# A change to a kernel

A Trainium2 kernel in raw Bass. Each change is traced through the code before it is run; then its result is given, and at the end why.

## The inputs

From the reference program:

~~~python
kernel_name = 'mk_early_fusion_d1_tok_img4096_r4_9c5c8c'
~~~

The reference program's inputs, by name, type and shape:

~~~text
x: float32 [16, 128, 64, 2]
txt: float32 [16, 77, 1024]
L0_tok_log_dt: float32 [128]
L0_tok_B: float32 [128, 64, 2]
L0_tok_inv_A_real: float32 [128, 64]
L0_tok_A_imag: float32 [128, 64]
L0_attn_Wqkv: float32 [1024, 1088]
L0_attn_Wo: float32 [1024, 1024]
L0_ffn_base_W: float32 [1024, 1024]
L0_ffn_base_b: float32 [1024]
L0_ffn_router_W: float32 [15, 1024]
L0_ffn_router_b: float32 [15]
L0_ffn_A: float32 [8, 16, 1024]
L0_ffn_B: float32 [8, 1024, 16]
L0_ffn_expert_map: int32 [15]
~~~

## The kernel

This version passes the check below. Parts that the changes do not touch are left out, as marked.

~~~python
import math
from contextlib import ExitStack
import numpy as np
import concourse.bass as bass
from concourse import mybir
F32, F32R, I32 = mybir.dt.float32, mybir.dt.float32r, mybir.dt.int32
ALU, ACT, AX = mybir.AluOpType, mybir.ActivationFunctionType, mybir.AxisListType
SEQS, CH, STATES = 16, 128, 64
TXT, DM = 77, 1024
S = CH + TXT
TOK = SEQS * S
HEADS, HD = 32, 32
# ... lines 13 to 24 left out
SLOTS = 9
BANKS = 3
GH = 8
UNITS = 8
TILES = [(0, 0, CH), (0, CH, TXT), (1, 0, CH), (1, CH, TXT)]
# ... lines 30 to 36 left out
NEWTON = 3
# ... lines 38 to 54 left out
    def wait(self, apart=False):
# ... lines 56 to 66 left out
RSQRT_LINKS = 1 + 3 * NEWTON
# ... lines 68 to 75 left out
def rsqrt_newton(nc, link, y, v, t):
    for k in range(RSQRT_LINKS):
        link(rsqrt_step(nc, k, y, v, t))
def exp_exact(nc, link, y, x, n, r):
    v = nc.vector
    link(v.tensor_scalar(n, x, 1.0 / math.log(2.0), ROUND, ALU.mult, ALU.add))
    link(v.tensor_scalar(n, n, ROUND, None, ALU.subtract))
    link(v.scalar_tensor_tensor(out=r, in0=n, scalar=-0.693359375, in1=x, op0=ALU.mult, op1=ALU.add))
    link(v.scalar_tensor_tensor(out=r, in0=n, scalar=0.693359375 - math.log(2.0), in1=r, op0=ALU.mult, op1=ALU.add))
    link(v.tensor_scalar(y, r, 1.0 / 5040, None, ALU.mult))
    for k in (6, 5, 4, 3, 2, 1):
        link(v.scalar_tensor_tensor(out=y, in0=y, scalar=1.0 / math.factorial(k), in1=r, op0=ALU.add, op1=ALU.mult))
    link(v.tensor_scalar(n.bitcast(I32), n, 2.0 ** 23, 127 * 2.0 ** 23, ALU.mult, ALU.add))
    link(v.scalar_tensor_tensor(out=y, in0=y, scalar=1.0, in1=n, op0=ALU.add, op1=ALU.mult))
def mixer_block(nc, ctx, io, W):
    def sb(name, shape, dt=F32):
        return ctx.enter_context(nc.sbuf_tensor(name, shape, dt))
    def sem(name):
        return ctx.enter_context(nc.semaphore(name))
# ... lines 95 to 99 left out
    turn_b, mag_b = (W["ht"][:, 2 * i:2 * i + 2, :].rearrange("p s d -> p (s d)").rearrange("p (h b) -> p h b", h=HCH) for i in range(2))
# ... lines 101 to 109 left out
    chain, mag_ready = sem("mix_dve_chain"), sem("mag_ready")
# ... lines 111 to 137 left out
    with nc.Block() as block:
        @block.sync
        def _(sp):
# ... lines 141 to 150 left out
            for step in range(MIX_STEPS):
# ... lines 152 to 159 left out
                if step == FINE:
                    sp.wait_ge(q_ready, Q_PARTS)
                    for c in range(2):
                        sp.dma_start(W["ht"][0:TXT, 2 * c + 1, :], io["txt"][c]).then_inc(W["h_loaded"][2 * c + 1], 16)
# ... lines 164 to 168 left out
            for c in range(2):
                sp.dma_start(W["ht"][0:CH, 2 * c, :], io["h_dram"][c * S:c * S + CH, :]).then_inc(W["h_loaded"][2 * c], 16)
# ... lines 171 to 225 left out
        def _(dve):
            one = Chain(dve, chain)
# ... lines 228 to 237 left out
            v.scalar_tensor_tensor(out=F_D, in0=F_D, scalar=ROUND, in1=TURNS, op0=ALU.subtract, op1=ALU.subtract).then_inc(ph_ready, 1)
# ... lines 239 to 241 left out
            for i in (1, 2):
                link(v.tensor_scalar(tab[:, i], tab[:, 0], phase[:, 2 * i:2 * i + 1], ROUND, ALU.add, ALU.add))
                v.scalar_tensor_tensor(out=tab[:, i], in0=tab[:, i], scalar=ROUND, in1=tab[:, 0], op0=ALU.subtract, op1=ALU.subtract).then_inc(ph_ready, 1)
            dve.wait_ge(re_ready, 1)
            v.tensor_tensor(tab[:, 3], RE.unsqueeze(2).to_broadcast((128, CH, AH)), ab, ALU.mult).then_inc(ph_ready, 1)
            def lo_piece(k):
                dve.wait_ge(w_hi, k + 1)
                v.tensor_tensor(piece(W["wq_lo"], k), piece(W["wq_lo"], k).bitcast(F32), piece(W["wq_hi"], k).bitcast(F32), ALU.subtract).then_inc(w_lo, 1)
            def fraction(step, link):
# ... lines 251 to 259 left out
                v.scalar_tensor_tensor(out=q, in0=q, scalar=ROUND, in1=turn_b[:], op0=ALU.subtract, op1=ALU.subtract).then_inc(frac_ready, 1)
# ... lines 261 to 281 left out
            link(v.tensor_tensor(TH, TH, T4, ALU.subtract))
# ... lines 283 to 288 left out
            free(v.tensor_tensor(DRE, T0, T1, ALU.subtract))
            link(v.tensor_tensor(DIM_, TH, T4, ALU.add))
            def tables(part, link, free):
# ... lines 292 to 301 left out
                free(v.tensor_tensor(G1[:, hs], ta, tc, ALU.subtract))
                v.scalar_tensor_tensor(out=G2[:, hs], in0=td, scalar=-1.0, in1=te, op0=ALU.mult, op1=ALU.subtract).then_inc(tab_ready, 1)
# ... lines 304 to 329 left out
            for c in range(2):
                dve.wait_ge(W["h_loaded"][2 * c + 1], 16)
                x = W["ht"][0:TXT, 2 * c + 1, :]
# ... lines 333 to 336 left out
            for k in range(RSQRT_LINKS):
                link(rsqrt_step(nc, k, rs[0:TXT], ve[0:TXT], rt[0:TXT]))
            for c in range(2):
                x = W["ht"][0:TXT, 2 * c + 1, :]
                v.tensor_scalar(x, x, mvt[0:TXT, c, 0:1], rs[0:TXT, c:c + 1], ALU.subtract, ALU.mult).then_inc(txt_done, 1)
# ... lines 342 to 360 left out
def attention_block(nc, ctx, io, W):
    def sb(name, shape, dt=F32):
        return ctx.enter_context(nc.sbuf_tensor(name, shape, dt))
    def pb(name, shape):
        return ctx.enter_context(nc.psum_tensor(name, shape, F32))
    def sem(name):
        return ctx.enter_context(nc.semaphore(name))
# ... lines 368 to 370 left out
    ht = W["ht"]
    stats, mv = sb("stats", [128, 4, 2, 6]), sb("mv", [128, 4, 2])
    rstd, rtmp, veps = sb("rstd", [128, 4]), sb("rtmp", [128, 4]), sb("veps", [128, 4])
# ... lines 374 to 393 left out
    chain = sem("att_dve_chain")
    xn_ready = sem("xn_ready")
# ... lines 396 to 405 left out
    rows_ready = sem("rows_ready")
# ... lines 407 to 412 left out
    Q_SLOT = [MAIN.index(("q", k)) for k in range(KC)]
    KV_SLOT = MAIN.index("kv")
# ... lines 415 to 419 left out
    def ln_chunk(slot, i, after):
        at = (slot - LN_SLOT) % SLOTS * GH + i - after
        return LN_AT.index(at) if at in LN_AT else None
# ... lines 423 to 431 left out
    def att_unit(slot, lag):
        for back in range(2):
            if slot + back * SLOTS - lag in SCORE_SLOT:
                return back, SCORE_SLOT.index(slot + back * SLOTS - lag)
# ... lines 436 to 440 left out
    def wo_piece(last, slot, i, after=0):
        turn = GH * slot + i - after + (GH * SLOTS if last is None else 0)
        return SPLIT_AT.index(turn) if last in (True, None) and turn in SPLIT_AT else None
# ... lines 444 to 447 left out
    def out_half(slot, i, after=0):
        at = GH * slot + i - OUT_FROM - after
# ... lines 450 to 455 left out
    def wo_stage(n):
        return ht[:, n % WO_RING, :].rearrange("p (k m) -> p k m", k=KC)
# ... lines 458 to 466 left out
        for slot in range(SLOTS):
# ... lines 468 to 476 left out
    with nc.Block() as block:
        @block.sync
        def _(sp):
            def load_h(p, s):
                c, t0, n = TILES[s]
                r0 = p * PT + (c * S + t0)
                sp.dma_start(ht[0:n, s, :], io["h_dram"][bass.ds(r0, n), :]).then_inc(h_loaded[s], 16)
# ... lines 484 to 506 left out
            def load_res(t):
                sp.dma_start(ht[:, RES_SLOT[t], :], io["h_dram"][t * 128:(t + 1) * 128, :]).then_inc(res_loaded[t], 16)
            def store_res(t):
                sp.wait_ge(half_read, 2 * t + 2)
                sp.dma_start(io["h_dram"][t * 128:(t + 1) * 128, :], ht[:, RES_SLOT[t], :]).then_inc(res_stored, 16)
# ... lines 512 to 561 left out
        def _(pe):
            def scores(p, j, i):
                g, b = j // 2, j % 2
                if i == 0:
# ... lines 566 to 569 left out
                    if isinstance(p, int) and p + j == 0:
                        pe.wait_ge(rows_ready, 3)
# ... lines 572 to 577 left out
            def turn(p, j, i):
# ... lines 579 to 605 left out
            def turn_ln(p, i):
                banks = banks_of(p)
                if i == 0:
                    pe.wait_ge(xn_ready, 4 * p + 4)
# ... lines 610 to 613 left out
                for s, (c, t0, n) in enumerate(TILES):
                    at = c * S + t0
                    last = nc.tensor.transpose(pr[banks[i]][:, at:at + n], ht[0:n, s, i * 128:(i + 1) * 128], ident[0:n, 0:n])
# ... lines 617 to 659 left out
                                            start=(k == 0 and m == 0), stop=(k == KC - 1 and m == 2))
                if k == KC - 1:
                    last.then_inc(half_done, 1)
            def body(p, first, last):
                for slot, main, sj, tj, aj in slots(p, first, last):
                    for i in range(GH):
                        if sj is not None:
                            scores(*sj, i)
                        turning = tj if i >= 4 else aj
                        if turning is not None:
                            turn(*turning, (i + 4) % GH)
                        if main is not None:
                            main_step(p, slot, main, i)
                        if last is None and out_half(slot, i)[0] is not None:
                            out_step(*out_half(slot, i))
                        chunk, pair = ln_chunk(slot, i, 0), ln_pair(p, slot, first, last)
                        if chunk is not None and pair is not None:
                            turn_ln(pair, chunk)
                        if i == 6 and aj is not None:
                            values(*aj)
            pe.wait_ge(const_ready, 1)
            for i in range(KC):
                turn_ln(0, i)
            visit(body)()
        @block.scalar
        def _(act):
            def exp_head(p, j, i):
                act.wait_ge(scores_biased, 64 * p + 8 * j + i + 1)
                for t, (rows, cols) in enumerate(((slice(0, CH), slice(0, CH)), (slice(0, TXT), slice(CH, CH + S)))):
                    at = (rows, j % 2, i // 4, t, slice(i % 4, i % 4 + 1))
                    last = nc.scalar.activation(P[rows, j % 2, i, cols], P[rows, j % 2, i, cols], ACT.Exp, scale=-1.0,
                                                bias=nmax[at], accum_out=den[at])
                last.then_inc(exp_done, 1)
            def a_hi(t):
                act.wait_ge(ta_loaded[t], 16)
                if t >= 2:
                    act.wait_ge(half_done, 2 * (t - 1))
                nc.scalar.activation(aT[t % 2][0], W["at"][:, t % 2], ACT.Copy).then_inc(ta_hi, 1)
            def hi_ln(p, i):
                act.wait_ge(ln_turned, KC * p + i + 1)
                nc.scalar.activation(xT[0][:, i, :], pr[banks_of(p)[i]][:, 0:PT], ACT.Copy).then_inc(ln_hi, 1)
            def hi_part(p, slot):
                what, src = MAIN[slot], pr[MAIN_BANK[slot]]
                act.wait_ge(main_done, SLOTS * p + slot + 1)
                if what == "kv":
                    wait_count(act, scores_done, 64 * p)
                    if isinstance(p, int) and p == 0:
                        act.wait_ge(rows_ready, 2)
                    for v in range(2):
                        nc.scalar.activation(Ks[0:96, v, :, 0:S], src[0:96, 0:PT].rearrange("p (b t) -> p b t", b=2), ACT.Copy)
                    nc.scalar.activation(vT[96:128, :], src[96:128, 0:PT], ACT.Copy).then_inc(main_hi, 1)
                else:
                    k = what[1]
                    wait_count(act, q_stacked[k % 2], 16 * STACKS * (4 * p + k // 2))
                    nc.scalar.activation(q_hi[:, k % 2, :], src[:, 0:PT], ACT.Copy, scale=-SCALE).then_inc(main_hi, 1)
            def body(p, first, last):
                for slot, main, sj, tj, aj in slots(p, first, last):
                    for i in range(GH):
                        if i == 0 and slot == 0 and not first:
                            hi_part(p - 1, SLOTS - 1)
                        if i == 0 and slot >= 1 and main is not None:
                            hi_part(p, slot - 1)
                        chunk, pair = ln_chunk(slot, i, 1), ln_pair(p, slot, first, last)
                        if chunk is not None and pair is not None:
                            hi_ln(pair, chunk)
                        if sj is not None:
                            exp_head(*sj, i)
                        k = wo_piece(last, slot, i)
                        if k is not None:
                            act.wait_ge(wo_loaded[k // 2], 16)
                            nc.scalar.activation(half_of(part_of(W["wq_hi"], k // 2), k % 2), half_of(wo_stage(k // 2), k % 2),
                                                 ACT.Copy).then_inc(wo_hi, 1)
                        if last is None and GH * slot + i in A_HI_AT:
                            a_hi(A_HI_AT.index(GH * slot + i))
                        if i == 6 and aj is not None:
                            q, j = aj
                            act.wait_ge(av_done, 8 * q + j + 1)
                            wait_count(act, att_stored[j % 2], 16 * (4 * q + j // 2))
                            nc.scalar.activation(att[:, j % 2].rearrange("p c t -> p (c t)"), av[:, 0:2 * S], ACT.Copy).then_inc(att_copied, 1)
            act.wait_ge(const_ready, 1)
# ... lines 740 to 750 stand in the diff
                        pool.wait_ge(recip_done, 16 * q + 2 * j + half + 1)
                        for t, (n, cols) in enumerate(((CH, slice(0, CH)), (TXT, slice(CH, CH + S)))):
                            w = P[0:n, j % 2, 4 * half:4 * half + 4, cols]
                            r = rden[0:n, j % 2, half, t, :].unsqueeze(2).to_broadcast((n, 4, cols.stop - cols.start))
                            lastp = nc.gpsimd.tensor_tensor(w, w, r, ALU.mult)
                        lastp.then_inc(probs_ready, 1)
            nc.gpsimd.memset(Ks[:].bitcast(F32), 0.0).then_inc(rows_ready, 1)
            pool.wait_ge(rows_ready, 1)
            pool.wait_ge(const_loaded, 32)
            pool.wait_ge(xn_ready, 4)
            nc.gpsimd.tensor_copy(Ks[96:100], crow[96:100, 16:16 + 4 * (S + 1)].rearrange("p (v b t) -> p v b t", v=2, b=2)).then_inc(rows_ready, 1)
            nc.gpsimd.tensor_copy(Qs[96:100].rearrange("p s h t -> p (s h) t"),
                                  crow[96:100, 0:16].unsqueeze(2).to_broadcast((4, 16, PT))).then_inc(rows_ready, 1)
            visit(body)()
# ... lines 765 to 772 stand in the diff
            def bias_head(p, j, i):
                wait_apart(dve, scores_done, 64 * p + 8 * j + i + 1, const_loaded, 32)
                for t, (n, cols, m) in enumerate(((CH, slice(0, CH), slice(CH, 2 * CH)), (TXT, slice(CH, CH + S), slice(0, S)))):
                    lastv = v.tensor_tensor_reduce(P[0:n, j % 2, i, cols], sc[i % 2][0:n, cols], mask[0:n, m], 1.0, 3.0e38,
                                                   ALU.add, ALU.min, nmax[0:n, j % 2, i // 4, t, i % 4:i % 4 + 1])
                lastv.then_inc(scores_biased, 1)
            def recip(p, j, half):
                dve.wait_ge(exp_done, 64 * p + 8 * j + 4 * half + 4)
                v.reciprocal(rden[:, j % 2, half], den[:, j % 2, half]).then_inc(recip_done, 1)
            def copy_turned(p, j, i):
                dve.wait_ge(transposed, 64 * p + 8 * j + i + 1)
                if i == 0:
                    wait_count(dve, av_done, 8 * p + j - 1)
                v.tensor_copy(PTR[:, j % 2, i, :], pt[i % 2][:, 0:S + TXT]).then_inc(pT_copied, 1)
            def a_lo(t, half):
                dve.wait_ge(ta_hi, t + 1)
                v.tensor_tensor(half_of(aT[t % 2][1], half), half_of(W["at"][:, t % 2], half), half_of(aT[t % 2][0], half).bitcast(F32),
                                ALU.subtract).then_inc(ta_lo, 1)
            def add_half(half):
                t, cols = half // 2, slice(512 * (half % 2), 512 * (half % 2) + 512)
                dve.wait_ge(half_done, half + 1)
                dve.wait_ge(res_loaded[t], 16)
                v.tensor_tensor(ht[:, RES_SLOT[t], cols], pr[half % BANKS][:, 0:512], ht[:, RES_SLOT[t], cols], ALU.add).then_inc(half_read, 1)
            def lo_ln(p, i):
                dve.wait_ge(ln_hi, KC * p + i + 1)
                v.tensor_tensor(xT[1][:, i, :], pr[banks_of(p)[i]][:, 0:PT], xT[0][:, i, :].bitcast(F32), ALU.subtract).then_inc(ln_read, 1)
            def lo_part(p, slot):
                what, src = MAIN[slot], pr[MAIN_BANK[slot]]
                dve.wait_ge(main_hi, SLOTS * p + slot + 1)
                if what == "kv":
                    rows = src[HD:2 * HD, 0:PT].rearrange("p (b t) -> p b t", b=2)
                    for var in range(2):
                        at = Ks[HD:2 * HD, var, :, 0:S]
                        lastv = v.tensor_tensor(at, rows, at.bitcast(F32), ALU.subtract)
                    lastv.then_inc(main_read, 1)
                else:
                    k = what[1]
                    v.scalar_tensor_tensor(out=q_lo[:, k % 2, :], in0=src[:, 0:PT], scalar=-SCALE,
                                           in1=q_hi[:, k % 2, :].bitcast(F32), op0=ALU.mult, op1=ALU.subtract).then_inc(main_read, 1)
            def copy_v(p):
                dve.wait_ge(vt_turned, p + 1)
                wait_count(dve, av_done, 8 * p)
                src = pr[VT_BANK][:, 0:128].rearrange("p (b t d) -> p b t d", b=2, t=2)
                v.tensor_copy(V0[:], src[:, :, 0, :])
                v.tensor_copy(V1[0:TXT], src[0:TXT, :, 1, :]).then_inc(vt_read, 1)
            def ln_stats(p, step, link):
                s, part = step // 3, step % 3
                n = TILES[s][2]
                if part == 0:
                    dve.wait_ge(h_loaded[s], 16 * (p + 1))
                if part < 2:
                    link.issued(v.bn_stats(stats[0:n, s, part, :], ht[0:n, s, 512 * part:512 * part + 512]))
                else:
                    link.wait(apart=link.met is not None)
                    link.issued(v.bn_aggr(mv[0:n, s, :], stats[0:n, s].rearrange("p a b -> p (a b)")))
            def ln_rstd(step, link):
                link.wait()
                if step == 0:
                    link.issued(v.tensor_scalar(veps[:], mv[:, :, 1], EPS, None, ALU.add))
                else:
                    link.issued(rsqrt_step(nc, step - 1, rstd[:], veps[:], rtmp[:]))
            def ln_apply(p, s, link, tiles=1):
                n = TILES[s][2]
                if s == 0:
                    link.wait()
                v.tensor_scalar(ht[0:n, s, :], ht[0:n, s, :], mv[0:n, s, 0:1], rstd[0:n, s:s + 1],
                                ALU.subtract, ALU.mult).then_inc(xn_ready, tiles)
            def body(p, first, last):
                link = Chain(dve, chain, CHAINS * (p + 1) - TEXT_CHAINS if last is False else 0, const_ready)
                for slot, main, sj, tj, aj in slots(p, first, last):
                    for i in range(GH):
                        chunk, pair = ln_chunk(slot, i, 2), ln_pair(p, slot, first, last)
                        if chunk is not None and pair is not None:
                            lo_ln(pair, chunk)
                        if sj is not None:
                            bias_head(*sj, i)
                        if i == LO_AT and slot == 0 and not first:
                            lo_part(p - 1, SLOTS - 1)
                        if i == (KV_LO_AT if MAIN[slot - 1] == "kv" else LO_AT) and slot >= 1 and main is not None:
                            lo_part(p, slot - 1)
                        if i == 2 and slot == V_SLOT and main is not None:
                            copy_v(p)
                        k = wo_piece(last, slot, i, LO_AFTER)
                        if k is not None:
                            dve.wait_ge(wo_hi, k + 1)
                            hi, lo = (half_of(part_of(W[w], k // 2), k % 2) for w in ("wq_hi", "wq_lo"))
                            v.tensor_tensor(lo, half_of(wo_stage(k // 2), k % 2), hi.bitcast(F32), ALU.subtract).then_inc(wo_lo, 1)
                        for half in range(2):
                            if last is None and GH * slot + i - half in A_LO_AT:
                                a_lo(A_LO_AT.index(GH * slot + i - half), half)
                        if last is None and out_half(slot, i, 1)[1] == KC - 1:
                            add_half(out_half(slot, i, 1)[0])
                        if i == RECIP_AT[1] and tj is not None:
                            recip(*tj, 1)
                        if i == RECIP_AT[0] and sj is not None:
                            recip(*sj, 0)
                        if last is False:
                            turn = GH * slot + i
                            if STATS_AT <= turn < STATS_AT + 12:
                                ln_stats(p + 1, turn - STATS_AT, link)
# ... lines 873 to 881 stand in the diff
            v.memset(den[:], 1.0)
            v.memset(mv[:], 1.0)
            for bank in pt:
                v.memset(bank[:, 0:S + TXT], 0.0)
            link = Chain(dve, chain)
            for s in (0, 2):
                for part in range(3):
                    ln_stats(0, 3 * s + part, link)
            for step in range(RSQRT_LINKS + 1):
                ln_rstd(step, link)
            for s in (0, 2):
                ln_apply(0, s, link, 2)
            dve.wait_ge(const_loaded, 32)
            v.memset(PTR[:, 0, 0, 0:1], 0.0).then_inc(const_ready, 1)
            for i in range(KC):
                lo_ln(0, i)
            visit(body)()
def mlp_block(nc, ctx, io, W):
    def sb(name, shape, dt=F32):
        return ctx.enter_context(nc.sbuf_tensor(name, shape, dt))
    def pb(name):
        return ctx.enter_context(nc.psum_tensor(name, [128, 512], F32))
    def sem(name):
        return ctx.enter_context(nc.semaphore(name))
    ident = W["ident"]
    PIECES = KC + 2
    COLS = ARW + DM
    TURN_AT = 5
    CHUNKS = [(0, 390), (390, 780), (780, COLS)]
    w_hi, w_lo = sb("w2_hi", [128, KC, COLS], F32R), sb("w2_lo", [128, KC, COLS], F32R)
    def w2_part(w, k):
        if k < KC:
            return w[:, k, ARW:COLS]
        half = (k - KC) * KC // 2
        return w[:, half:half + KC // 2, 0:ARW]
    RESIDUAL_AFTER = 6
    def raw(k):
        return w2_part(w_lo, k).bitcast(F32)
    def part(hi_lo, off, n, w):
        return [t[:, off:off + n * w].rearrange("p (k m) -> p k m", k=n) for t in hi_lo]
    early = (W["wq_hi"], W["wq_lo"])
    wo, wB = part(early, 0, KC, DM), part(early, KC * DM, 1, DM)
    w2 = (w_hi, w_lo)
    base_b, rout_b = W["ht"][:, 3, :], sb("rout_b", [128, ROUTES])
    emap, emapf, sel_map = sb("emap", [128, ROUTES], I32), sb("emapf", [128, ROUTES]), sb("sel_map", [128, EXPERTS, ROUTES])
    at, a_loaded = W["at"], W["a_loaded"]
    aT = [sb("aT_hi", [128, 2, KC, 128], F32R), sb("aT_lo", [128, 2, KC, 128], F32R)]
    h2, xn = W["ht"][:, 0:2, :], W["ht"][:, 2, :]
    xT = [sb("x2T_hi", [128, KC, 128], F32R), sb("x2T_lo", [128, KC, 128], F32R)]
    stats, mv, rstd, rtmp, veps = sb("stats2", [128, 2, 6]), sb("mv2", [128, 2]), sb("rstd2", [128, 1]), sb("rtmp2", [128, 1]), sb("veps2", [128, 1])
    lg, m8, nm = sb("lg", [128, ROUTES]), sb("m8", [128, 8]), sb("nm", [128, 1])
    ex, e8, er, dn, rd = sb("ex", [128, ROUTES]), sb("e8", [128, 8]), sb("er", [128, ROUTES]), sb("dn", [128, 1]), sb("rd", [128, 1])
    w8 = sb("w8", [128, EXPERTS])
    z, wsel = sb("z", [128, ER]), sb("wsel", [128, EXPERTS, ROUTES])
    zT = [sb("zT_hi", [128, 128], F32R), sb("zT_lo", [128, 128], F32R)]
    wo_ps, x_ps, base_ps = [pb("wo0"), pb("wo1")], [pb("x0"), pb("x1")], [pb(f"b{i}") for i in range(len(CHUNKS))]
    ar_ps, z_ps = base_ps[0], pb("zp")
    OUT_AT = [(max(lo, ARW) - lo, slice(max(lo, ARW) - ARW, hi - ARW)) for lo, hi in CHUNKS]
    const_loaded, w_loaded = sem("mlp_const_loaded"), [sem(f"w2_loaded{i}") for i in range(PIECES)]
    hi_split, lo_split = sem("w2_hi_done"), sem("w2_lo_done")
    r_loaded = [sem("r_loaded0"), sem("r_loaded1")]
    a_hi, a_lo, wo_done, wo_read = sem("a_hi"), sem("a_lo"), sem("wo_done"), sem("wo_read")
    first_hi, first_lo = sem("first_hi"), sem("first_lo")
    x_ready, biased = sem("x2_ready"), sem("h2_biased")
    xT_done, xT_hi, xT_lo = sem("x2T_done"), sem("x2T_hi_done"), sem("x2T_lo_done")
    ar_done, logits_ready, exp_ready, z_ready = sem("ar_done"), sem("logits_ready"), sem("router_exp"), sem("z_ready")
    zT_done, zT_hi, zT_lo = sem("zT_done"), sem("zT_hi_done"), sem("zT_lo_done")
    base_done, first_read, out_ready, setup, chain = sem("base_done"), sem("b0_read"), sem("out_ready"), sem("mlp_setup"), sem("mlp_chain")
    out_stored = [sem("out_stored0"), sem("out_stored1")]
    def visit(eng, body):
        size = lambda u: 0 if u > FULL else (REST if u == LATER - 1 else 128)
        pairs = (LATER - 3) // 2
        for u in range(2):
            body(u, u % 2, u // 2, 128, 128, 128)
        with eng.Fori(1, pairs) as i:
            for par in range(2):
                body(i * 2 + par, par, i, 128, 128, 128)
        for u in range(2 * pairs, FULL + 1):
            body(u, u % 2, u // 2, size(u), size(u + 1), size(u + 2))
    def attends(u):
# ... lines 962 to 968 left out
    with nc.Block() as block:
# ... lines 970 to 1107 left out
        LINKS = (5 + RSQRT_LINKS) + 9
        @block.vector
        def _(dve):
            v = nc.vector
            def residual_ln(t, par, half_t, n, link):
# ... lines 1113 to 1121 left out
                link.done(v.bn_aggr(mv[0:n, :], stats[0:n].rearrange("p a b -> p (a b)")))
                link.done(v.tensor_scalar(veps[0:n], mv[0:n, 1:2], EPS, None, ALU.add))
                rsqrt_newton(nc, link.done, rstd[0:n], veps[0:n], rtmp[0:n])
                wait_count(dve, xT_done, 2 * t)
                v.tensor_scalar(xn[0:n, :], x[0:n, :], mv[0:n, 0:1], rstd[0:n, 0:1], ALU.subtract, ALU.mult).then_inc(x_ready, 1)
            def lo_first(half, ready, done):
                k = slice(half * KC // 2, (half + 1) * KC // 2)
                dve.wait_ge(ready, 1)
                v.tensor_tensor(aT[1][:, 0, k, :], at[:, 0, k, :], aT[0][:, 0, k, :].bitcast(F32), ALU.subtract).then_inc(done, 1)
            def att_lo(t, par, n):
                dve.wait_ge(a_hi, t + 1)
                v.tensor_tensor(aT[1][:, par, :, 0:n], at[:, par, :, 0:n], aT[0][:, par, :, 0:n].bitcast(F32), ALU.subtract).then_inc(a_lo, 1)
            def x_lo(t, n, half):
# ... lines 1135 to 1137 left out
                v.tensor_tensor(xT[1][:, c, 0:n], src, xT[0][:, c, 0:n].bitcast(F32), ALU.subtract).then_inc(xT_lo, 1)
# ... lines 1139 to 1143 left out
            def router(t, n, link):
# ... lines 1145 to 1151 left out
                link.done(v.tensor_tensor(er[0:n], ex[0:n], er[0:n], ALU.subtract))
# ... lines 1153 to 1160 left out
            def body(t, par, half_t, n, n1, n2):
                fewer = 0 if attends(t) else t + 1 - LATER
                link = Chain(dve, chain, LINKS * t + (5 + RSQRT_LINKS) - fewer, setup)
# ... lines 1164 to 1168 left out
                v.tensor_tensor(zT[1][:, 0:n], z_ps[:, 0:n], zT[0][:, 0:n].bitcast(F32), ALU.subtract).then_inc(zT_lo, 1)
# ... lines 1170 to 1185 left out
            for k in range(PIECES):
                dve.wait_ge(hi_split, k + 1)
                v.tensor_tensor(w2_part(w_lo, k), raw(k), w2_part(w_hi, k).bitcast(F32), ALU.subtract).then_inc(lo_split, 1)
                if k == RESIDUAL_AFTER:
                    residual_ln(0, 0, 0, 128, Chain(dve, chain))
# ... lines 1191 to 1198 left out
def build(nc, io):
    with ExitStack() as whole:
        W = {"ident": whole.enter_context(nc.sbuf_tensor("ident", [128, 128], F32))}
        W["ht"] = whole.enter_context(nc.sbuf_tensor("ht", [128, 4, DM], F32))
        W["h_loaded"] = [whole.enter_context(nc.semaphore(f"h_loaded{i}")) for i in range(4)]
        for n in ("wq_hi", "wq_lo"):
            W[n] = whole.enter_context(nc.sbuf_tensor(n, [128, (KC + 1) * DM], F32R))
        with ExitStack() as ctx:
            mixer_block(nc, ctx, io, W)
        W["at"] = whole.enter_context(nc.sbuf_tensor("at", [128, 2, KC, 128], F32))
        W["a_loaded"] = [whole.enter_context(nc.semaphore(f"a_loaded{i}")) for i in range(2)]
# ... lines 1210 to 1220 left out
    for slot in range(2):
# ... lines 1222 to 1229 left out
        both = np.stack([pos[0] if late == 0 else zero, pos[0] if late == 1 else zero])
# ... lines 1231 to 1285 left out
~~~

## The check

Each version is built for the chip and then run in the instruction-level simulator with its race detector on. The run must end, and the outputs must be finite and agree with the reference within bounds. A version can fail by a data race, a semaphore race, a deadlock, NaN or inf, wrong values, a read of memory that it has not written, or a refusal by the build. The simulator fills memory that was never written with NaN and refuses most reads of bytes that still belong to an earlier tile.

## Change 1, to the kernel above

~~~diff
--- before.py
+++ after.py
@@ -740,11 +740,22 @@
             for i in range(KC):
                 hi_ln(0, i)
             visit(body)()
+        APPLY_AT = [(5, 1), (5, 0), (6, 0), (7, 0)]
+        CHAINS, TEXT_CHAINS = 8 + 4 + 1 + RSQRT_LINKS, 4 + 2
         @block.gpsimd
         def _(pool):
+            def apply_ln(p, s):
+                n = TILES[s][2]
+                if s == 0:
+                    pool.wait_ge(rows_ready, 3)
+                    pool.wait_ge(chain, CHAINS * (p + 1) - TEXT_CHAINS)
+                nc.gpsimd.tensor_scalar(ht[0:n, s, :], ht[0:n, s, :], mv[0:n, s, 0:1], rstd[0:n, s:s + 1],
+                                        ALU.subtract, ALU.mult).then_inc(xn_ready, 1)
             def body(p, first, last):
                 for slot, main, sj, tj, aj in slots(p, first, last):
                     for unit, half in ((tj, 1), (sj, 0)):
+                        if last is False and (slot, half) in APPLY_AT:
+                            apply_ln(p + 1, APPLY_AT.index((slot, half)))
                         if unit is None:
                             continue
                         q, j = unit
@@ -765,8 +776,6 @@
         RECIP_AT = (5, 2)
         LO_AT, KV_LO_AT = 1, 3
         STATS_AT, RSTD_RATE = 14, 1
-        APPLY_AT, APPLY_EVERY = 38, 1
-        CHAINS, TEXT_CHAINS = 8 + 4 + 1 + RSQRT_LINKS, 4 + 2
         @block.vector
         def _(dve):
             v = nc.vector
@@ -873,9 +882,6 @@
                             for step in range(RSQRT_LINKS + 1):
                                 if turn == STATS_AT + 12 + step // RSTD_RATE:
                                     ln_rstd(step, link)
-                            for s in range(4):
-                                if turn == APPLY_AT + APPLY_EVERY * s:
-                                    ln_apply(p + 1, s, link)
                         turning = tj if i >= 4 else aj
                         if turning is not None:
                             copy_turned(*turning, (i + 4) % GH)
~~~

### Trace

1. The diff, hunk by hunk.
- Hunk 1a moves `CHAINS, TEXT_CHAINS` above the GpSimd block and redefines `APPLY_AT` as four (slot, half) places.
- Hunk 1b adds `apply_ln` on GpSimd. It reads and writes `ht[0:n, s, :]`, reads `mv` and `rstd`, waits on `rows_ready` and `chain`, and increments `xn_ready` by 1.
- Hunk 1c calls `apply_ln(p + 1, ...)` in the GpSimd `body` when `last is False`.
- Hunk 2 removes the old `APPLY_AT, APPLY_EVERY` and the old `CHAINS` line.
- Hunk 3 removes the VectorE calls `ln_apply(p + 1, s, link)`, and with them the `link.wait()` at `s == 0`.

2. Names and legality. `CHAINS` is still defined before the VectorE body uses it. `APPLY_EVERY` has no printed user left. `ht`, `mv` and `rstd` are fp32 SBUF tensors, so GpSimd gets no PSUM operand. Both pointer scalars are fp32, and every operand starts at partition 0 with n = 128 or 77. No memory is added.

3. The `chain` count. RSQRT_LINKS = 1 + 3·3 = 10, so CHAINS = 8 + 4 + 1 + 10 = 23 and TEXT_CHAINS = 6. The prologue handles tiles 0 and 2 only: 4 `bn_stats`, 2 `bn_aggr` and 11 `ln_rstd` steps, 17 links = 23 − 6. Body 0 starts its `Chain` at 23·1 − 6 = 17, which agrees, and adds 12 + 11 = 23 links to reach 40. GpSimd in body 0 calls `apply_ln(1, 0)` and waits for 23·2 − 6 = 40. In body 3 the chain runs from 86 to 109, and `apply_ln(4, 0)` waits for 23·5 − 6 = 109. The body with `last` True has no stats and no apply. The internals of `Chain` are left out; one increment per link fits these counts. Value 40 is the last `rsqrt_step`, so `mv`, `rstd` and the `bn_stats` reads of `ht` are finished. The `h_loaded` waits reach GpSimd through the same chain.

4. Order of the four applies. The loop visits `(tj, 1)` before `(sj, 0)`, so the order is (5,1), (5,0), (6,0), (7,0), giving s = 0, 1, 2, 3. The call stands before `if unit is None: continue`, so it fires in every such body. The waits at s = 0 precede the other three applies in the queue. The four tiles are disjoint columns of `ht`, and each partition stays with the same core.

5. Can GpSimd's wait on `chain` close a cycle? The `ln_rstd` steps sit at turns 14 + 12 + 0..10 = 26..36, the last in slot 4, i = 4. GpSimd waits at the start of its slot 5. VectorE up to turn 36 waits for `h_loaded`, `main_hi`, `transposed` and similar counts; where these stem from GpSimd normalisations, those are in earlier slots. Tile 3 is applied at (7,0), after `recip(*tj, 1)` at turn 8·7 + 2 = 58 if slot 7 has a `tj`. PE's first LN transpose then needs `xn_ready >= 4p + 4`. `LN_SLOT` and `LN_AT` are left out, so whether that transpose comes before turn 58 in PE's order cannot be checked.

6. Does `pool.wait_ge(rows_ready, 3)` resolve? `rows_ready` is raised three times, all by GpSimd: the memset, the `Ks` copy and the `Qs` copy. The value 3 needs all three and arrives in the prologue.

7. The `xn_ready` counts. The prologue adds 2 + 2 = 4 on VectorE, and each body now adds 4 on GpSimd. `turn_ln(p, 0)` waits for `4 * p + 4`: 4, 8, 12 and so on. The totals are unchanged, but the semaphore now has two incrementing engines. Could PE's wait for 4 be met by a mix, such as 2 from VectorE and 2 from GpSimd? GpSimd passes `pool.wait_ge(xn_ready, 4)` before its two copies, and `rows_ready >= 3` ties `apply_ln` to their completion. VectorE's four therefore precede every GpSimd increment. PE's own wait for 4 comes before `scores`, which leads through bias, exp and `recip_done` to GpSimd waits ahead of slot 5. The wait for 8 needs all four applies of pair 1. Later applies follow `chain`, then `h_loaded`, then a reload of `ht` that must follow the previous transposes. That question closes on `pool.wait_ge(xn_ready, 4)`.

8. The removed `link.wait()`. It made VectorE wait for the last `rsqrt_step` before anything later. The next users of `veps`, `rtmp` and `rstd` on VectorE are in `ln_rstd` of the following body, which opens with `link.wait()` on later chain values, so they remain ordered on that engine.

9. The new cross-engine hazard: GpSimd reads `mv` and `rstd` for pair p+1 in body p, and VectorE rewrites them in body p+1. The writers are `bn_aggr(mv[0:n, s, :])` at turns 16, 19, 22, 25 and `rstd` from turn 27. Is there a chain from the read to the write? The apply increments `xn_ready`, and PE waits for `4(p+1) + 4` in `turn_ln(p+1, 0)`. PE's transposes feed `ln_turned`, ScalarE's `hi_ln` waits on it and raises `ln_hi`, and VectorE's `lo_ln` waits on `ln_hi`. Separately, `ln_stats(p+2, 0)` waits for `h_loaded[s] >= 16(p+3)`. That load overwrites `ht[:, s]`, which `turn_ln(p+1)` reads, so it has to wait for those transposes; the SP wait is in lines left out. That wait already carries PE's knowledge of `xn_ready`, whichever engine raised it. All four applies thus precede the first `bn_aggr` of the next body.

10. Other users of `ht`. `wo_stage` and `load_res` write `ht` only for `last` True or None, after the final `turn_ln`, which waited on the last four applies. The applies in body 0 read `mv` rows written by `bn_aggr` for all four tiles at turns 16 to 25. Rows 77 to 127 of the text tiles are not read, since n = 77.

11. Neighbours on GpSimd. The adjacent instructions are `tensor_tensor(w, w, r)` on `P` and `rden`, which share no bytes with the applies. The Trainium skill's GPSIMD Engine Reference warns that consecutive Pool instructions are no barrier between cores. That bites when one instruction reads what another core just wrote, and no such read exists here. The arithmetic is the same subtract and multiply in fp32.

12. Weighing. The counts on `chain` (40, 109) and `xn_ready` (8, 12, ...) agree with the code, and no printed line shows a fault. Two risks remain, both resting on lines left out. The first is a deadlock if PE's first LN chunk precedes turn 58. The second is the SP wait behind the reload of `ht`. The riskiest new access is GpSimd's read of `rstd` and `mv`. It is closed ahead by `pool.wait_ge(chain, CHAINS * (p + 1) - TEXT_CHAINS)` and behind by `pe.wait_ge(xn_ready, 4 * p + 4)`. The version is expected to pass.

Verdict before the run: it passes the check (chance of passing: 73 in 100).

### Result

The version passed the check. It also gave the right result on a Trainium2 chip.

## Why change 1 passed

A near version failed with a data race:

~~~text
RaceCondition: Serialization hazard (Pool instruction with Q7 core 0 reading SBUF partitions 96-111 then Pool instruction with Q7 core 6 reading SBUF partitions 96-111): the earlier instruction is Pool instruction #7 and engine Pool is only synchronized with Pool instructions through #6 when the current instruction issues; two Q7 cores both reading, or both writing, the same 16 SBUF partitions at the same time can corrupt data and hang the Pool engine (seen on trn2 hardware). Make the Pool engine wait for the earlier instruction's completion before it issues the current one.
Earlier instruction:
[cut]
~~~

From that version to this one:

~~~diff
--- before.py
+++ after.py
@@ -748,4 +748,5 @@
                 n = TILES[s][2]
                 if s == 0:
+                    pool.wait_ge(rows_ready, 3)
                     pool.wait_ge(chain, CHAINS * (p + 1) - TEXT_CHAINS)
                 nc.gpsimd.tensor_scalar(ht[0:n, s, :], ht[0:n, s, :], mv[0:n, s, 0:1], rstd[0:n, s:s + 1],
~~~

The apply moves safely because `pool.wait_ge(chain, CHAINS * (p + 1) - TEXT_CHAINS)` (40 for pair 1) orders it after the last `rsqrt_step`, and `pe.wait_ge(xn_ready, 4 * p + 4)` orders the transposes after it.

The weak place is on GpSimd itself. The prologue copies into `Ks[96:100]` and `Qs[96:100]` read `crow[96:100]`. Cores are counted from the operand's start partition, so core 0 serves partitions 96-111 there. `apply_ln` starts at partition 0 with n = 128, so core 6 serves the same partitions.

The deciding rule comes from the message: two Q7 cores must not both read, or both write, the same 16 partitions at once. Shared bytes are not needed, and GpSimd itself must wait for the earlier instruction's completion.

`pool.wait_ge(rows_ready, 3)` supplies that wait: the memset and the two copies each add 1, so 3 needs all of them finished. The near version lacks only this line and fails with core 0 against core 6. The instruction text is cut; the pair is likely the `Qs` copy and the first `tensor_scalar` of `apply_ln`.

The same copies stand in the earlier kernel, which passes. There every GpSimd `tensor_tensor` follows a `recip_done` wait that leads back to PE's `pe.wait_ge(rows_ready, 3)`.

The trace in hindsight. The outcome was reached without naming the hazard. Step 6 counted `rows_ready` to 3 correctly and step 7 noted that it ties `apply_ln` to the copies' completion, but only for `xn_ready`. Step 11 is too narrow in "That bites when one instruction reads what another core just wrote, and no such read exists here": by the message, two cores merely reading partitions 96-111 suffices, and the copies from `crow[96:100]` (core 0) and the apply (core 6) form such a pair. Step 11 is also false in naming only `tensor_tensor(w, w, r)` as the neighbours, and step 7 is false in placing `recip_done` waits on GpSimd "ahead of slot 5" in body 0. Such a wait would lead back to `pe.wait_ge(rows_ready, 3)` and would have ordered the near version too, so its failure shows that the first apply follows the prologue copies with no such wait between them. The counts 17, 40, 109 and turns 26 to 36 recount correctly. Steps 3, 5 and 9 rested on left-out lines; the pass settles both doubts of step 12, the deadlock and the reload of `ht`.

To carry over. When work moves onto GpSimd, compare the start partition of each new instruction with that of earlier GpSimd instructions covering the same partitions. Where the starts differ (96 against 0 here), look for a wait that makes GpSimd see the earlier instruction's completion, even if no bytes are shared.
